# A change to a kernel

A Trainium2 kernel in raw Bass. Each change is traced through the code before it is run; then its result is given, and at the end why.

## The inputs

From the reference program:

~~~python
kernel_name = 'mk_prb_d1_jaxref_r4_88d2cc'
~~~

The reference program's inputs, by name, type and shape:

~~~text
L0_attn_x: float32 [16, 512, 256]
L0_attn_Wq: float32 [256, 256]
L0_attn_Wk: float32 [256, 256]
L0_attn_Wv: float32 [256, 256]
L0_attn_Wo: float32 [256, 256]
L0_attn_qn_w: float32 [16]
L0_attn_kn_w: float32 [16]
L0_ffn_centroids: float32 [8, 256]
L0_ffn_ln_g: float32 [256]
L0_ffn_ln_b: float32 [256]
L0_ffn_w1: float32 [8, 256, 1024]
L0_ffn_b1: float32 [8, 1024]
L0_ffn_w2: float32 [8, 1024, 256]
L0_ffn_b2: float32 [8, 256]
~~~

## The kernel

This version passes the check below. Parts that the changes do not touch are left out, as marked.

~~~python
import numpy as np
import concourse.bass as bass
from concourse import mybir
from contextlib import ExitStack
F32 = mybir.dt.float32
F32R = mybir.dt.float32r
BF16 = mybir.dt.bfloat16
I32 = mybir.dt.int32
U32 = mybir.dt.uint32
ALU = mybir.AluOpType
ACT = mybir.ActivationFunctionType
AX = mybir.AxisListType
B, N, D = 16, 512, 256
H, DH = 16, 16
# ... lines 15 to 17 left out
P = 128
NT = T // P
CH = N // P
KD = D // P
NFC = F // P
LN_EPS = 1e-5
RMS_EPS = float(np.finfo(np.float32).eps)
LOWEST = float(np.finfo(np.float32).min)
SCALE = DH ** -0.5
# ... lines 27 to 41 left out
XRING = 10
XB = 3
# ... lines 44 to 80 left out
    if at == 2 * (B - SCORE_FROM):
        return B - 1
    return SCORE_FROM + at // 2 if at in range(0, 2 * (B - 1 - SCORE_FROM), 2) else None
def routed(at):
    ex, i = divmod(at - ROUTE, ROUNDS)
# ... lines 86 to 91 stand in the diff
    return PERIODS * (nb - 1) + (1, 5)[u]
def back_at(nb, u):
    return squares_at(nb, u) + 2
def attention_and_routing(nc, a, out, k, ctx):
    x_batch = a["x"].rearrange("b (c p) d -> b p c d", p=P)
# ... lines 97 to 101 left out
    def sb2(name, shape, dt, later):
        with nc.sbuf_tensor(name, shape, dt) as first:
# ... lines 104 to 107 left out
    def sem(name):
        return ctx.enter_context(nc.semaphore(name))
    ctx.enter_context(nc.allow_low_precision(reason="counts of at most NT tokens are exact in bfloat16"))
    w_act = {n: [sb2(f"w{n}{i}", [P, KD, D], F32R, ("act", F32)) for i in range(2)] for n in "qk"}
    w = {n: [sb(f"w{n}{i}", [P, KD, D], F32R) for i in range(2)] for n in "vo"}
    for n in "qk":
        w[n] = [first for first, _ in w_act[n]]
    qk_row = sb("qk_row", [P, 2, DH])
    wq_row = sb("wq_row", [P, DH])
    flag_f = sb("flag_f", [1, 1])
    flag = sb("flag", [1, 1], I32)
    eps_rms = sb("eps_rms", [P, 1])
    cent = sb("cent", [P, KD, E])
    centg = sb("centg", [P, KD, 32])
    oc = sb("oc", [P, E])
    xb = [sb(f"xb{i}", [P, CH, D]) for i in range(XB)]
# ... lines 124 to 130 left out
    xT = [sb(f"xT{i}", [P, KD, N]) for i in range(XRING) if not 2 <= i < 6]
# ... lines 132 to 134 left out
    xh = [sb(f"xh{i}", [P, KD, N], F32R) for i in range(2)]
    xl = [sb(f"xl{i}", [P, KD, N], F32R) for i in range(2)]
    raw_nT = [sb2(f"raw{u}", [P, 2, N], F32, ("nT", F32R)) for u in range(2)]
    raw = [first for first, _ in raw_nT]
    sq = sb("sq", [P, 2, N])
    ssq = sb("ssq", [P, 64])
    lg = sb("lg", [P, 64])
    rs = [sb(f"rs{u}", [P, 64]) for u in range(2)]
    full = sb("full", [P, 2, N])
    hi = sb("hi", [P, 2, N], F32R)
    lo = sb("lo", [P, 2, N], F32R)
    stack = {n: [sb(f"st{n}{u}", [P, 4, N], F32R) for u in range(2)] for n in "qk"}
# ... lines 147 to 154 left out
    onf = sb("onf", [P, N])
# ... lines 156 to 163 left out
    ones_h = sb("ones_h", [P, P], BF16)
# ... lines 165 to 175 left out
    zero = sb("zero", [P, NT])
    csum = sb("csum", [P, 1 + NT])
# ... lines 178 to 180 left out
    taken = sb("taken", [P, NT])
    sel_last = sb("sel_last", [P, NT], BF16)
    rank_last = sb("rank_last", [P, NT])
    slot = sb("slot", [P, NT])
# ... lines 185 to 189 left out
    S = [ps(f"S{i}", [P, 2, N]) for i in range(2)]
    pv = ps("pv", [P, N])
    W = [ps(f"W{i}", [P, N]) for i in range(2)]
    R = ps("R", [P, N])
    c_w = {n: sem(f"c_load_{n}") for n in "qkvo"}
# ... lines 195 to 200 stand in the diff
    s_proj, s_raw, s_sq, s_ssq, s_lg, s_rs, s_rk, s_rsq, s_rq, s_full, s_hi, s_lo = (
        sem(f"s_{n}") for n in ("proj", "raw", "sq", "ssq", "lg", "rs", "rk", "rsq", "rq", "full", "hi", "lo"))
    s_part = {(n, part): sem(f"s_part_{n}_{part}") for n in "qk" for part in ("hi", "lo")}
    s_stack = [sem(f"s_stack{u}") for u in range(2)]
    s_vp, s_v, s_qk, s_exp, s_pv, s_oT, s_rden, s_otok, s_on, s_onh, s_onl, s_wo, s_ao = (
        sem(f"s_{n}") for n in ("vp", "v", "qk", "exp", "pv", "oT", "rden", "otok", "on", "onh", "onl", "wo", "ao"))
    s_out = [sem(f"s_out{i}") for i in range(2)]
    g_mm, g_red, g_neg, g_turn, g_shf, g_shh, g_shl, g_out, g_in = (
        sem(f"g_{n}") for n in ("mm", "red", "neg", "turn", "shf", "shh", "shl", "out", "in"))
    r_split, r_key, r_ge, r_pc, r_cnt, r_dg, r_best, r_ch, r_tie, r_sel, r_rank, r_place, r_last, r_eq, r_hot, r_tok, r_order, r_kept = (
# ... lines 211 to 217 stand in the diff
    hot_e = [xb[0][:, i, :].bitcast(BF16).rearrange("p (t q) -> p t q", t=COLS) for i in range(2)]
    word = xb[0][:, 0:2, :].rearrange("p c d -> p (c d)").bitcast(I32)
    part = xb[1][:, 0:2, :].rearrange("p c d -> p (c d)").bitcast(I32)
    low = xb[2][:, 0:2, :].rearrange("p c d -> p (c d)").rearrange("p (e t) -> p e t", e=E)
    high_key, low_key = R[:, 5 * NT:6 * NT], R[:, 6 * NT:7 * NT]
    CONSTS = 8
    def load_x(e, m):
# ... lines 225 to 230 stand in the diff
        e.wait_ge(s_hi if part == "hi" else s_lo, done)
        if nb and part == "hi" and n == "k":
            e.wait_ge(s_stack[u], 192 * nb)
        e.dma_start(parts_dram[u, i, ("hi", "lo").index(part)],
                    (hi if part == "hi" else lo)[:, i, :].bitcast(F32)).then_inc(s_part[n, part], 16)
    def put_parts(e, nb, u):
        for n in "kq":
            put_part(e, nb, u, n, "hi")
            put_part(e, nb, u, n, "lo")
    def stack_rows(e, u, n, part, r):
        src = parts_dram[u, "qk".index(n), part].rearrange("(p e d) n -> e d p n", e=2, d=DH)
        for h in range(2):
            e.dma_start(stack[n][u][64 * h + DH * r:64 * h + DH * (r + 1), :, :].bitcast(F32),
                        src[h]).then_inc(s_stack[u], 16)
    def get_stack(e, nb, u):
        if nb:
            e.wait_ge(s_qk, HS * (nb - 1) + 16 * u + 16)
        half = 16 * (2 * nb + u + 1)
        e.wait_ge(s_part["k", "hi"], half)
        stack_rows(e, u, "k", 0, 0)
        stack_rows(e, u, "k", 0, 2)
        e.wait_ge(s_part["k", "lo"], half)
        stack_rows(e, u, "k", 1, 1)
        e.wait_ge(s_part["q", "hi"], half)
        stack_rows(e, u, "q", 0, 0)
# ... lines 256 to 261 stand in the diff
            e.dma_start(shift_dram[i], sh[i][:, :].bitcast(F32)).then_inc(g_out, 16)
        e.wait_ge(g_out, 32 * (n + 1))
        for i in range(2):
            src = shift_dram[i].rearrange("(p e c) q -> e p (c q)", e=2, c=CH)
            for h in range(2):
                row = 64 * h + 48 + i
# ... lines 268 to 274 stand in the diff
            e.dma_start(dst, src).then_inc(c_const, 16)
# ... lines 276 to 287 stand in the diff
            with e.If(needed > 0):
                shift_sync(e, 2 * b, 0)
            if b:
                put_parts(e, b, 1)
            get_stack(e, b, 1)
            with e.If(needed > 0):
                shift_sync(e, 2 * b + 1, 1)
            if nb < B:
                put_parts(e, nb, 0)
                get_stack(e, nb, 0)
            if b == B - 2:
# ... lines 299 to 321 stand in the diff
                               xT[m % XRING][:, d, :].rearrange("p (c q) -> p c q", c=CH)[:, :, 32 * j:32 * j + 32],
                               start=(d == 0), stop=(d == KD - 1))
# ... lines 324 to 344 stand in the diff
                d, (px, pw) = j // 3, PRODUCTS[j % 3]
                ins = e.matmul(W[i][:, c * D:(c + 1) * D], (xh, xl)[px][nb % 2][:, d, at:at + P], w["v"][pw][:, d, :],
                               start=(j == 0), stop=(j == 5))
        ins.then_inc(s_vp, 1)
    def project_o(e, b, i):
        e.wait_ge(s_onl, 2 * b + 2)
        if b + 2 < B:
            e.wait_ge(s_v, 2 * (b + 2) + i + 1)
        else:
            e.wait_ge(s_ao, 2 * (b - 1) + i + 1)
        for c in range(2):
            at = (2 * i + c) * P
            for j in range(6):
                u, (px, pw) = j // 3, PRODUCTS[j % 3]
                ins = e.matmul(W[i][:, c * D:(c + 1) * D], (onh, onl)[px][:, u, at:at + P], w["o"][pw][:, u, :],
# ... lines 360 to 373 left out
    def weigh(e, t):
        b, u, g, c = t // 16, t // 8 % 2, t // 4 % 2, t % 4
        e.wait_ge(s_exp, 2 * t + 2)
        if t % 16 == 0:
            e.wait_ge(s_v, 2 * b + 2)
# ... lines 379 to 386 left out
    def shift_tensor(e, n, u):
# ... lines 388 to 396 left out
        e.transpose(S[0][0:32, 0, 0:P], mx[:, :, :, :].rearrange("p a b c -> p (a b c)"), k["ident"][:, :]).then_inc(g_turn, 1)
        e.wait_ge(g_shl, n + 1)
        e.wait_ge(g_in, 64 * (n + 1))
    def route_tensor(e, ex, i):
        if i == 0 and ex:
# ... lines 402 to 406 left out
            e.matmul(R[:, 2 * NT:3 * NT], ones_h[:, :], sel[:, :], start=True, stop=True).then_inc(r_rank, 1)
        if ex == E - 1:
            e.matmul(R[:, 3 * NT:4 * NT], below[:, :], sel_last[:, :], start=True, stop=True)
            e.matmul(R[:, 4 * NT:5 * NT], ones_h[:, :], sel_last[:, :], start=True, stop=True).then_inc(r_rank, 1)
        elif i < STEPS:
            e.wait_ge(r_pc, STEPS * ex + i + 1)
            e.matmul(R[:, 0:CAND], ones_h[:, :], part_cnt[:, :], start=True, stop=True).then_inc(r_cnt, 1)
        else:
            e.wait_ge(r_ch, 3 * ex + 3)
            e.matmul(R[:, 0:1], ones_h[:, :], gt_cnt[:, :], start=True, stop=True)
            e.matmul(R[:, NT:2 * NT], below[:, :], eq[:, :], start=True, stop=True)
            e.matmul(R[:, 2 * NT:3 * NT], ones_h[:, :], eq[:, :], start=True, stop=True).then_inc(r_tie, 1)
    def order_tensor(e, i):
        e.wait_ge(r_hot, i + 1)
        e.wait_ge(r_tok, i + 1)
        for t in range(COLS):
            ins = e.matmul(R[:, 0:2 * NT], hot_p[i % HOT][:, t, :], hot_t[i % HOT][:, t, :],
                           start=(i == 0 and t == 0), stop=(i == PERIODS - 1 and t == COLS - 1))
        ins.then_inc(r_order, 1)
    def tensor_program(e, x):
# ... lines 427 to 454 stand in the diff
            for kk in range(PERIODS):
                at = PERIODS * b + kk
                if kk % 4 == 0:
                    with e.If(needed > 0):
                        u = kk // 4
# ... lines 460 to 468 left out
                if scored(at - 3) is not None:
                    score_x(e, scored(at - 3))
# ... lines 471 to 489 left out
                if scored(at - 2) is not None:
                    turn_x(e, scored(at - 2), 1)
# ... lines 492 to 503 left out
        e.wait_ge(x["f_nf"], 2)
        project_o(e, B - 1, 1)
    def evict_xT(e, m, d):
        e.wait_ge(s_turn, 2 * m + d + 1)
        if m >= XRING:
# ... lines 509 to 517 stand in the diff
        if n:
            e.wait_ge(s_rs, n)
# ... lines 520 to 526 stand in the diff
        if b:
            e.wait_ge(s_out[i], 16 * b)
        e.activation(ao[i][:, :, :].rearrange("p c d -> p (c d)"), W[i][:, :], ACT.Copy).then_inc(s_ao, 1)
    def put_out(e, b, i):
        e.wait_ge(s_ao, 2 * b + i + 1)
        e.dma_start(out_batch[b][:, 2 * i:2 * i + 2, :], ao[i][:, :, :]).then_inc(s_out[i], 16)
    def softmax(e, n):
        e.wait_ge(s_qk, n + 1)
        if n >= RING:
# ... lines 536 to 556 stand in the diff
            nb = b + 1
            for kk in range(PERIODS):
                at = PERIODS * b + kk
                if scored(at - 2) is not None:
                    evict_xT(e, scored(at - 2), 0)
                if scored(at - 3) is not None:
                    evict_xT(e, scored(at - 3), 1)
                    if scored(at - 3) + XB < B:
                        load_x(e, scored(at - 3) + XB)
# ... lines 566 to 568 left out
                for u in range(2):
                    if nb < B and squares_at(nb, u) + 1 == at:
                        inverse_rms(e, nb, u)
# ... lines 572 to 578 left out
            evict_o(e, B - 1, i)
            put_out(e, B - 1, i)
    def moments(e, m):
        e.wait_ge(s_x[m % XB], 16 * (m // XB + 1))
# ... lines 583 to 588 stand in the diff
        for c in range(CH):
            ins = e.bn_aggr(mv[m % 2][:, c, :], st[m % 2][:, c, :])
        ins.then_inc(s_mv, 1)
        e.wait_ge(s_mv, m + 1)
        if m >= 2:
            e.wait_ge(s_rstd, m - 1)
        e.tensor_scalar(veps[m % 2][:, :], mv[m % 2][:, :, 1], LN_EPS, None, ALU.add).then_inc(s_ve, 1)
    def norm_x(e, m):
        e.wait_ge(s_rstd, m + 1)
        for c in range(CH):
            ins = e.tensor_scalar(xb[m % XB][:, c, :], xb[m % XB][:, c, :], mv[m % 2][:, c, 0:1], rstd[m % 2][:, c:c + 1],
                                  ALU.subtract, ALU.mult)
        ins.then_inc(s_xn, 1)
    def second_variance(e, m):
        i, n = m % 2, 3 * m
        if m >= 2:
            e.wait_ge(s_rstd2, m - 1)
        e.tensor_tensor(var2[i][:, :], rstd[i][:, :], rstd[i][:, :], ALU.mult).then_inc(s_v2, 1)
        e.wait_ge(s_v2, n + 1)
        e.tensor_tensor(var2[i][:, :], var2[i][:, :], mv[i][:, :, 1], ALU.mult).then_inc(s_v2, 1)
# ... lines 609 to 621 stand in the diff
            e.wait_ge(s_sm, m)
        e.transpose(sT[:, :, :].rearrange("p c e -> p (c e)"), R[:, 0:P]).then_inc(s_sT, 1)
        e.wait_ge(s_sT, m + 1)
        e.wait_ge(s_rstd2, m + 1)
        if m:
            e.wait_ge(s_score, m)
        e.tensor_tensor(sm[:, :, :], sT[:, :, 0:E], rstd2[m % 2][:, :].unsqueeze(2).broadcast_to([P, CH, E]),
                        ALU.mult).then_inc(s_sm, 1)
        e.wait_ge(s_sm, m + 1)
        e.tensor_tensor(scores[:, :, CH * m:CH * (m + 1)].rearrange("p e c -> p c e"), sm[:, :, :],
# ... lines 632 to 638 stand in the diff
    def sum_squares(e, nb, u):
        n = 2 * nb + u
        e.wait_ge(s_sq, 2 * n + 2)
        if n:
            e.wait_ge(s_lg, n)
        e.tensor_reduce(ssq[:, :], sq[:, :, :].rearrange("p n (r d) -> p (n r) d", d=DH), AX.X, ALU.add).then_inc(s_ssq, 1)
    def turn_back(e, nb, u, n):
        done = 2 * nb + u
        if n == "k":
            e.wait_ge(s_rk, done + 1)
        else:
            e.wait_ge(s_rq, done + 1)
        if done:
            e.wait_ge(s_lo, 2 * (done - 1) + (1 if n == "k" else 2))
        i = "qk".index(n)
        e.transpose(full[:, i, :], raw[u][:, i, :]).then_inc(s_full, 1)
    def copy_v(e, nb, i):
        e.wait_ge(s_vp, 2 * nb + i + 1)
        if nb >= 2:
            e.wait_ge(s_pv, 16 * (nb - 1))
        e.tensor_copy(v[nb % 2][:, 2 * i:2 * i + 2, :, 0:DH],
                      W[i][:, :].rearrange("p (c h d) -> p c h d", c=2, h=H)).then_inc(s_v, 1)
    def denominators(e, b, q):
# ... lines 662 to 665 left out
        e.transpose(oT[n % 2][:, :, :].rearrange("p r w -> p (r w)"), pv[:, :]).then_inc(s_oT, 1)
        e.wait_ge(s_oT, n + 1)
        e.reciprocal(rden[n % 2][:, :], oT[n % 2][:, :, DH]).then_inc(s_rden, 1)
    def turn_o(e, b, u):
# ... lines 670 to 673 left out
        e.transpose(onf[:, :], otok[:, :, :].rearrange("p r w -> p (r w)")).then_inc(s_on, 1)
    def shift_vector(e, n):
        for i in range(16):
            p, c = i // 4, i % 4
            e.wait_ge(g_mm, 16 * n + i + 1)
            e.tensor_reduce(mx[:, p, :, c], S[i % 2][:, :, :], AX.X, ALU.max).then_inc(g_red, 1)
        e.wait_ge(g_red, 16 * n + 16)
        e.tensor_scalar(mx[:, :, :, :], mx[:, :, :, :], -1.0, None, ALU.mult).then_inc(g_neg, 1)
        e.wait_ge(g_turn, n + 1)
        e.tensor_copy(shf[:, :], S[0][0:32, 0, 0:P]).then_inc(g_shf, 1)
# ... lines 684 to 686 left out
        e.tensor_tensor(sh[1][:, :], shf[:, :], sh[0][:, :].bitcast(F32), ALU.subtract).then_inc(g_shl, 1)
    def split_scores(e):
# ... lines 689 to 696 left out
        e.tensor_scalar(words, part, UNIT, None, ALU.mult).then_inc(r_split, 1)
# ... lines 698 to 700 left out
    def ask(e, ex, i):
        n = STEPS * ex + i
        if i == 0:
# ... lines 704 to 707 left out
            e.scalar_tensor_tensor(high_key, taken[:, :], TAKEN, scores[:, ex, :], ALU.mult, ALU.add).then_inc(r_key, 1)
            e.memset(best[:, :], START).then_inc(r_key, 1)
            e.wait_ge(r_key, 4 * ex + 2)
        elif i == HIGH_STEPS:
            e.wait_ge(r_best, n)
            e.scalar_tensor_tensor(low_key, high_key, best[:, 0:1], low[:, ex, :], ALU.subtract, ALU.add).then_inc(r_key, 1)
# ... lines 714 to 719 left out
        e.scalar_tensor_tensor(ge[:, :, :], key.unsqueeze(1).broadcast_to([P, CAND, NT]), best[:, 0:1],
                               cand[:, i, :].unsqueeze(2).broadcast_to([P, CAND, NT]), ALU.subtract, ALU.is_ge).then_inc(r_ge, 1)
        e.wait_ge(r_ge, n + 1)
        e.tensor_reduce(part_cnt[:, :], ge[:, :, :], AX.X, ALU.add).then_inc(r_pc, 1)
    def answer(e, ex, i):
        n = STEPS * ex + i
        e.wait_ge(r_cnt, n + 1)
        e.tensor_scalar(gem[:, :], R[:, 0:CAND], float(C), None, ALU.is_ge, ALU.add, accum_out=digit[:, :]).then_inc(r_dg, 1)
        e.wait_ge(r_dg, n + 1)
        e.scalar_tensor_tensor(best[:, :], digit[:, :], STEP[i], best[:, :], ALU.mult, ALU.add).then_inc(r_best, 1)
    def choose(e, ex):
# ... lines 731 to 735 left out
        e.tensor_reduce(gt_cnt[:, :], gt[:, :], AX.X, ALU.add).then_inc(r_ch, 1)
    def choose_ties(e, ex):
        e.wait_ge(r_tie, ex + 1)
        e.tensor_scalar(need[:, :], R[:, 0:1], -1.0, float(C), ALU.mult, ALU.add).then_inc(r_place, 1)
        e.tensor_tensor_scan(csum[:, 1:1 + NT], R[:, 2 * NT:3 * NT], zero[:, :], 0.0, ALU.add, ALU.add).then_inc(r_place, 1)
        e.wait_ge(r_place, 8 * ex + 2)
        e.tensor_tensor(rank[:, :], R[:, NT:2 * NT], csum[:, 0:NT], ALU.add).then_inc(r_place, 1)
        e.wait_ge(r_place, 8 * ex + 3)
        e.scalar_tensor_tensor(tie[:, :], rank[:, :], need[:, 0:1], eq[:, :], ALU.is_lt, ALU.mult).then_inc(r_place, 1)
        e.wait_ge(r_place, 8 * ex + 4)
        e.tensor_tensor(sel[:, :], gt[:, :], tie[:, :], ALU.add).then_inc(r_sel, 1)
        e.wait_ge(r_sel, 2 * ex + 1)
        e.tensor_tensor(taken[:, :], taken[:, :], sel[:, :], ALU.add).then_inc(r_sel, 1)
    def place(e, ex):
# ... lines 750 to 754 left out
        e.tensor_tensor_scan(csum[:, 1:1 + NT], R[:, 2 * NT:3 * NT], zero[:, :], 0.0, ALU.add, ALU.add).then_inc(r_place, 1)
        e.wait_ge(r_place, n + 1)
        e.tensor_tensor(rank[:, :], R[:, NT:2 * NT], csum[:, 0:NT], ALU.add).then_inc(r_place, 1)
        e.wait_ge(r_place, n + 2)
        e.scalar_tensor_tensor(rank[:, :], rank[:, :], float(C * ex), sel[:, :], ALU.add, ALU.mult).then_inc(r_place, 1)
        e.wait_ge(r_place, n + 3)
        e.tensor_tensor(slot[:, :], slot[:, :], rank[:, :], ALU.add).then_inc(r_place, 1)
    def rest(e):
        e.wait_ge(r_sel, 2 * (E - 1))
        e.tensor_scalar(sel_last[:, :], taken[:, :], -1.0, 1.0, ALU.mult, ALU.add).then_inc(r_last, 1)
    def place_rest(e):
        e.wait_ge(r_rank, E)
        e.wait_ge(r_place, 8 * (E - 1))
        e.tensor_tensor_scan(csum[:, 1:1 + NT], R[:, 4 * NT:5 * NT], zero[:, :], 0.0, ALU.add, ALU.add).then_inc(r_last, 1)
        e.wait_ge(r_last, 2)
        e.tensor_tensor(rank_last[:, :], R[:, 3 * NT:4 * NT], csum[:, 0:NT], ALU.add).then_inc(r_last, 1)
        e.wait_ge(r_last, 3)
        e.scalar_tensor_tensor(rank_last[:, :], rank_last[:, :], float(C * (E - 1)), sel_last[:, :], ALU.add, ALU.mult).then_inc(r_last, 1)
        e.wait_ge(r_last, 4)
        e.tensor_tensor(slot_i[:, :], slot[:, :], rank_last[:, :], ALU.add).then_inc(r_last, 1)
# ... lines 775 to 781 left out
    def order_columns(e, i):
# ... lines 783 to 789 left out
        at = slice(COLS * i, COLS * (i + 1))
        e.tensor_tensor(hot_e[i % 2], iota[:, 0:NT].unsqueeze(1).broadcast_to([P, COLS, NT]),
                        slot_t[:, at].unsqueeze(2).broadcast_to([P, COLS, NT]), ALU.is_equal).then_inc(r_eq, 1)
        e.tensor_tensor(hot_p[i % HOT], iota[:, :].unsqueeze(1).broadcast_to([P, COLS, P]),
                        slot_p[:, at].unsqueeze(2).broadcast_to([P, COLS, P]), ALU.is_equal)
        e.wait_ge(r_eq, i + 1)
        e.tensor_scalar(hot_t[i % HOT][:, :, 0:NT], hot_e[i % 2], tokens[:, 0:1], None, ALU.mult).then_inc(r_hot, 1)
    def keep_order(e):
        e.wait_ge(r_order, PERIODS)
        e.tensor_copy(slot[:, :], R[:, 0:NT]).then_inc(r_last, 1)
# ... lines 800 to 853 stand in the diff
            nb = b + 1
            for kk in range(PERIODS):
                at = PERIODS * b + kk
                if kk % 4 == 0:
# ... lines 858 to 928 left out
    def first_power(e, m):
# ... lines 930 to 932 left out
        e.tensor_tensor(rstd[m % 2][:, :], veps[m % 2][:, :], k["half"][:, 0:CH], ALU.pow).then_inc(s_rstd, 1)
    def second_power(e, m):
# ... lines 935 to 937 left out
        e.tensor_tensor(rstd2[m % 2][:, :], var2[m % 2][:, :], k["half"][:, 0:CH], ALU.pow).then_inc(s_rstd2, 1)
    def split_x(e, nb):
        src, i = xT[nb % XRING], nb % 2
        e.wait_ge(s_xT, 2 * nb + 2)
        if nb >= 2:
            e.wait_ge(s_vp, 2 * (nb - 1))
        e.tensor_copy(xh[i][:, :, :], src[:, :, :]).then_inc(s_xh, 1)
        e.wait_ge(s_xh, nb - 1)
        for d in range(KD):
# ... lines 947 to 953 stand in the diff
    def scale_qk(e, nb, u):
        n = 2 * nb + u
        q, kk = (raw[u][:, i, :].rearrange("p (r d) -> p r d", d=DH) for i in range(2))
        e.wait_ge(s_rs, n + 1)
        e.tensor_tensor(kk, kk, rs[u][:, 32:64].unsqueeze(2).broadcast_to([P, 32, DH]), ALU.mult).then_inc(s_rk, 1)
# ... lines 959 to 964 stand in the diff
            done = 2 * half + 2 - i
            e.wait_ge(s_full, done)
            if half:
                e.wait_ge(s_part[n, "hi"], 16 * half)
            e.tensor_copy(hi[:, i, :], full[:, i, :]).then_inc(s_hi, 1)
            e.wait_ge(s_hi, done)
            if half:
                e.wait_ge(s_part[n, "lo"], 16 * half)
            e.tensor_tensor(lo[:, i, :], full[:, i, :], hi[:, i, :].bitcast(F32), ALU.subtract).then_inc(s_lo, 1)
    def divide(e, b, q):
# ... lines 975 to 978 left out
        e.tensor_tensor(otok[:, :, DH * g:DH * (g + 1)], oT[n % 2][:, :, 0:DH],
                        rden[n % 2][:, :].unsqueeze(2).broadcast_to([P, 16, DH]), ALU.mult).then_inc(s_otok, 1)
    def split_o(e, b, u):
# ... lines 982 to 985 left out
        e.tensor_copy(onh[:, u, :], onf[:, :]).then_inc(s_onh, 1)
        e.wait_ge(s_onh, n + 1)
        e.tensor_tensor(onl[:, u, :], onf[:, :], onh[:, u, :].bitcast(F32), ALU.subtract).then_inc(s_onl, 1)
    def order_tokens(e, i):
        e.wait_ge(r_eq, i + 1)
        if i >= HOT:
            e.wait_ge(r_order, i - HOT + 1)
        e.tensor_tensor(hot_t[i % HOT][:, :, NT:2 * NT], hot_e[i % 2],
                        iota[:, COLS * i:COLS * (i + 1)].unsqueeze(2).broadcast_to([P, COLS, NT]), ALU.mult).then_inc(r_tok, 1)
# ... lines 995 to 1019 stand in the diff
        split_qk(e, 0, 1)
        for b in range(B):
            nb = b + 1
            for kk in range(PERIODS):
# ... lines 1024 to 1028 left out
                for m in (nb, nb + 1):
                    for i in range(4):
                        if m < B and qk_at(m, i) + 1 == at:
                            square(e, m, i)
# ... lines 1033 to 1035 left out
                for u in range(2):
                    if nb < B and squares_at(nb, u) + 1 == at:
                        scale_qk(e, nb, u)
# ... lines 1039 to 1062 left out
    tiles = dict(xT=xT, xb=xb, xh=xh, xl=xl, stack=stack, prob=prob, sq=sq, full=full, hi=hi, lo=lo,
# ... lines 1064 to 1067 left out
                 s_xl=s_xl, s_sc=s_sc, s_vp=s_vp, s_ssq=s_ssq, s_lo=s_lo, s_part=s_part, s_exp=s_exp, s_oT=s_oT, s_wo=s_wo,
# ... lines 1069 to 1072 left out
def experts(nc, a, out, k, ctx, t):
    U = 2
# ... lines 1075 to 1080 left out
    def sem(name):
        return ctx.enter_context(nc.semaphore(name))
# ... lines 1083 to 1116 left out
    f_const, f_one = sem("f_const"), sem("f_one")
    f_w1, f_w2, f_w1h, f_w1l, f_w2h, f_w2l = (sem(f"f_{n}") for n in ("w1", "w2", "w1h", "w1l", "w2h", "w2l"))
    f_b2 = [sem(f"f_b2{i}") for i in range(2)]
    f_g = [sem(f"f_g{u}") for u in range(G)]
    f_bn, f_mv, f_std, f_zs, f_zv, f_turn, f_nf, f_nh, f_nl, f_base = (
        sem(f"f_{n}") for n in ("bn", "mv", "std", "zs", "zv", "turn", "nf", "nh", "nl", "base"))
    f_up, f_act, f_hh, f_hv, f_hl, f_dn, f_y = (sem(f"f_{n}") for n in ("up", "act", "hh", "hv", "hl", "dn", "y"))
    f_out = [sem(f"f_out{u}") for u in range(2)]
    def load_w1(e, ex):
        if ex:
            e.wait_ge(f_w1l, SPLITS * ex)
        else:
            e.wait_ge(t["s_xl"], 2 * B)
# ... lines 1130 to 1139 left out
    def load_b2(e, ex):
# ... lines 1141 to 1144 left out
        e.dma_start(b2[ex % 2], a["b2"][ex:ex + 1].broadcast_to([P, D])).then_inc(f_b2[ex % 2], 16)
# ... lines 1146 to 1218 left out
    def round_w1(e, ex, i):
# ... lines 1220 to 1222 left out
        e.activation(piece1(w1[0], i), piece1(w1raw, i), ACT.Copy).then_inc(f_w1h, 1)
    def round_w2(e, ex, i):
# ... lines 1225 to 1230 left out
        e.activation(piece2(w2[0], i), piece2(w2raw, i), ACT.Copy).then_inc(f_w2h, 1)
# ... lines 1232 to 1239 left out
    def affine(e, n, d):
# ... lines 1241 to 1243 left out
        e.activation(nf[:, d, :], turned(n, d)[:, :], ACT.Identity, bias=k["offset"][:, d:d + 1],
                     scale=k["gain"][:, d:d + 1]).then_inc(f_nf, 1)
    def gelu(e, n, fc):
# ... lines 1247 to 1250 left out
        e.activation(act[fc % UP], up[fc % UP], ACT.Gelu_apprx_tanh,
                     bias=b1[:, n // U, fc:fc + 1]).then_inc(f_act, 1)
        if fc % 2:
# ... lines 1254 to 1258 left out
            e.activation(hid[n % 2][0][fc], act[fc % UP], ACT.Copy).then_inc(f_hh, 1)
# ... lines 1260 to 1281 left out
    def split_w1(e, ex, i):
        e.wait_ge(f_w1h, SPLITS * ex + i + 1)
        e.tensor_tensor(piece1(w1[1], i), piece1(w1raw, i), piece1(w1[0], i).bitcast(F32), ALU.subtract).then_inc(f_w1l, 1)
    def split_w2(e, ex, i):
        e.wait_ge(f_w2h, SPLITS * ex + i + 1)
        e.tensor_tensor(piece2(w2[1], i), piece2(w2raw, i), piece2(w2[0], i).bitcast(F32), ALU.subtract).then_inc(f_w2l, 1)
    def moments(e, n, c):
        if c == 0:
            e.wait_ge(f_g[n % G], 16 * CH * (n // G + 1))
            if n:
                e.wait_ge(f_mv, n)
        ins = e.bn_stats(st[:, c, :], g[n % G][:, c, :])
        if c == CH - 1:
            ins.then_inc(f_bn, 1)
# ... lines 1296 to 1311 left out
    def first_affine(e, d):
        e.wait_ge(f_turn, d + 1)
        if d == 0:
            e.wait_ge(t["s_lo"], 4 * B)
        e.tensor_scalar(nf[:, d, :], turned(0, d)[:, :], k["gain"][:, d:d + 1], k["offset"][:, d:d + 1],
                        ALU.mult, ALU.add).then_inc(f_nf, 1)
    def first_w1(e, i):
# ... lines 1319 to 1322 left out
        e.tensor_tensor(piece1(w1[1], i), piece1(w1raw, i), piece1(w1[0], i).bitcast(F32), ALU.subtract).then_inc(f_w1l, 1)
# ... lines 1324 to 1498 left out
~~~

## The check

Each version is built for the chip and then run in the instruction-level simulator with its race detector on. The run must end, and the outputs must be finite and agree with the reference within bounds. A version can fail by a data race, a semaphore race, a deadlock, NaN or inf, wrong values, a read of memory that it has not written, or a refusal by the build. The simulator fills memory that was never written with NaN and refuses most reads of bytes that still belong to an earlier tile.

## Change 1, to the kernel above

~~~diff
--- before.py
+++ after.py
@@ -86,6 +86,8 @@
     return (ex, i) if 0 <= ex < E else (None, None)
 def qk_at(nb, i):
     return PERIODS * (nb - 2) + 6 + i if i < 2 else PERIODS * (nb - 1) + i - 2
+def turn_of(nb, i):
+    return i if nb else i ^ 1
 def v_at(nb, i):
     return PERIODS * (nb - 1) + 2 + i
 def squares_at(nb, u):
@@ -195,6 +197,7 @@
     c_const, c_hi, c_lo, c_wq, c_flag, c_gain, c_offb, c_oc, c_ocs, c_dve, c_pool, c_below, c_pv = (
         sem(f"c_{n}") for n in ("const", "hi", "lo", "wq", "flag", "gain", "offb", "oc", "ocs", "dve", "pool", "below", "pv"))
     c_xh = [sem(f"c_xh{m}") for m in range(2)]
+    c_x0, c_ssq, c_lg, c_rs = (sem(f"c_{n}") for n in ("x0", "ssq", "lg", "rs"))
     s_x = [sem(f"s_x{i}") for i in range(XB)]
     s_bn, s_mv, s_ve, s_rstd, s_v2, s_rstd2, s_xn, s_turn, s_xT, s_sc, s_sT, s_sm, s_score, s_xh, s_xl = (
         sem(f"s_{n}") for n in ("bn", "mv", "ve", "rstd", "v2", "rstd2", "xn", "turn", "xT", "sc", "sT", "sm", "score", "xh", "xl"))
@@ -211,7 +214,7 @@
         sem(f"r_{n}") for n in ("split", "key", "ge", "pc", "cnt", "dg", "best", "ch", "tie", "sel", "rank", "place", "last",
                                 "eq", "hot", "tok", "order", "kept"))
     land = {n: xT[6 + i][:, 0, :].rearrange("p (d f) -> p d f", d=KD) for i, n in enumerate("qkvo")}
-    offb = sq[:, 0, 0:KD * P].rearrange("p (d f) -> p d f", d=KD)
+    offb = onf[:, 0:KD * P].rearrange("p (d f) -> p d f", d=KD)
     hot_p, hot_t = ([xT[8 + i // 2][:, i % 2, :].bitcast(BF16) if j == 0 else xT[6 + i // 2][:, i % 2, :].bitcast(BF16)
                      for i in range(HOT)] for j in range(2))
     hot_p, hot_t = ([h.rearrange("p (t q) -> p t q", t=COLS) for h in hs] for hs in (hot_p, hot_t))
@@ -225,6 +228,9 @@
         if m >= XB:
             e.wait_ge(s_turn, 2 * (m - XB) + 2)
         e.dma_start(xb[m % XB][:, :, :], x_batch[m]).then_inc(s_x[m % XB], 16)
+    def load_first_x(e, half):
+        at = slice(2 * half, 2 * half + 2)
+        e.dma_start(xb[0][:, at, :], x_batch[0][:, at, :]).then_inc((s_x[0], c_x0)[half], 16)
     def put_part(e, nb, u, n, part):
         i = "qk".index(n)
         done = 2 * (2 * nb + u) + (1 if n == "k" else 2)
@@ -256,6 +262,23 @@
         stack_rows(e, u, "q", 0, 1)
         e.wait_ge(s_part["q", "lo"], half)
         stack_rows(e, u, "q", 1, 2)
+    def first_stack(e):
+        put_part(e, 0, 0, "k", "hi")
+        put_part(e, 0, 0, "k", "lo")
+        e.wait_ge(c_pool, 1)
+        e.wait_ge(s_part["k", "hi"], 16)
+        stack_rows(e, 0, "k", 0, 0)
+        stack_rows(e, 0, "k", 0, 2)
+        put_part(e, 0, 0, "q", "hi")
+        e.wait_ge(s_part["k", "lo"], 16)
+        stack_rows(e, 0, "k", 1, 1)
+        put_part(e, 0, 0, "q", "lo")
+        e.wait_ge(c_dve, 1)
+        e.wait_ge(s_part["q", "hi"], 16)
+        stack_rows(e, 0, "q", 0, 0)
+        stack_rows(e, 0, "q", 0, 1)
+        e.wait_ge(s_part["q", "lo"], 16)
+        stack_rows(e, 0, "q", 1, 2)
     def shift_sync(e, n, u):
         e.wait_ge(g_shl, n + 1)
         for i in range(2):
@@ -268,7 +291,7 @@
                 e.dma_start(stack["q"][u][row:row + 1, :, :].bitcast(F32), src[h:h + 1]).then_inc(g_in, 16)
         e.wait_ge(g_in, 64 * (n + 1))
     def sync_program(e, x):
-        load_x(e, 0)
+        load_first_x(e, 0)
         for dst, src in ((k["ident"][:, :], a["ident"]), (cent[:, :, :], a["centroids"]),
                          (k["gain"][:, :], a["ln_g"]), (k["offset"][:, :], a["ln_b"]), (qk_row[:, :, :], a["qk_row"]),
                          (tokens[:, :], a["tokens"]), (cand[:, :, :], a["cand"]), (iota[:, :], a["iota"])):
@@ -276,12 +299,9 @@
         load_x(e, 1)
         e.dma_start(land["o"], a["wo"]).then_inc(c_w["o"], 16)
         load_x(e, 2)
+        first_stack(e)
         e.wait_ge(c_flag, 2)
         needed = e.value_load(flag[0:1, 0:1], min_val=0, max_val=1)
-        e.wait_ge(c_pool, 1)
-        e.wait_ge(c_dve, 1)
-        put_parts(e, 0, 0)
-        get_stack(e, 0, 0)
         put_parts(e, 0, 1)
         for b in range(B):
             nb = b + 1
@@ -299,23 +319,20 @@
                 x["load_first"](e)
     def turn_x(e, m, d):
         e.wait_ge(s_xn, m + 1)
-        if m < 2:
-            if d == 0 and m:
-                e.wait_ge(s_sT, 1)
-            if d and m:
-                e.wait_ge(s_v, 1)
-        elif d:
+        if m >= 2 and d:
             e.wait_ge(s_xT, 2 * m + 1)
-        else:
+        elif m >= 2:
             e.wait_ge(s_sT, m)
-        to = W[0] if d and m < 2 else R
+        to = S[m][:, d, :] if m < 2 else R[:, :]
         for c in range(CH):
             ins = e.transpose(to[:, c * P:(c + 1) * P], xb[m % XB][:, c, d * P:(d + 1) * P], k["ident"][:, :])
         ins.then_inc(s_turn, 1)
     def score_x(e, m):
         e.wait_ge(s_xT, 2 * m + 2)
-        if m < 2:
-            e.wait_ge(c_xh[m], 2)
+        if m == 0:
+            e.wait_ge(c_gain, 2)
+        elif m == 1:
+            e.wait_ge(s_sT, 1)
         for d in range(KD):
             for j in range(4):
                 ins = e.matmul(R[32 * j:32 * j + 32, 0:P], centg[:, d, :],
@@ -324,21 +341,23 @@
         ins.then_inc(s_sc, 1)
     def project_qk(e, nb, i):
         u, n = i // 2, "qk"[i % 2]
-        e.wait_ge(s_xl, 2 * nb + 2)
+        e.wait_ge(s_xl, 1 if nb == 0 else 2 * nb + 2)
         if i >= 2:
-            e.wait_ge(s_raw, 4 * nb + i - 1)
+            e.wait_ge(s_raw, 4 * nb + turn_of(nb, i) - 1)
         elif nb >= 3:
             e.wait_ge(s_ao, 2 * (nb - 3) + i + 1)
         elif nb:
             e.wait_ge(s_v, 2 * (nb - 1) + i + 1)
         for j in range(6):
             d, (pw, px) = j // 3, PRODUCTS[j % 3]
+            if nb == 0 and j == 3:
+                e.wait_ge(s_xl, 2)
             ins = e.matmul(W[i % 2][:, :], w[n][pw][:, d, u * P:(u + 1) * P], (xh, xl)[px][nb % 2][:, d, :],
                            start=(j == 0), stop=(j == 5))
         ins.then_inc(s_proj, 1)
     def project_v(e, nb, i):
         e.wait_ge(s_xl, 2 * nb + 2)
-        e.wait_ge(s_raw, 4 * nb + 3 + i)
+        e.wait_ge(s_raw, 4 * nb + 3 + i if nb else 4)
         for c in range(2):
             at = (2 * i + c) * P
             for j in range(6):
@@ -427,28 +446,31 @@
         e.wait_ge(c_const, 16 * CONSTS)
         turn_x(e, 0, 0)
         turn_x(e, 0, 1)
-        e.wait_ge(c_gain, 2)
+        for i in (1, 0, 3, 2):
+            e.wait_ge(c_hi, 2 - i % 2)
+            e.wait_ge(c_lo, 2 - i % 2)
+            project_qk(e, 0, i)
+        turn_x(e, 1, 0)
+        turn_x(e, 1, 1)
+        e.wait_ge(c_hi, 3)
+        e.wait_ge(c_lo, 3)
+        project_v(e, 0, 0)
+        project_v(e, 0, 1)
         score_x(e, 0)
         e.wait_ge(c_offb, 1)
         e.wait_ge(c_pv, 1)
         for d in range(KD):
             ins = e.matmul(pv[:, 0:E], offb[:, d, :], cent[:, d, :], start=(d == 0), stop=(d == KD - 1))
         ins.then_inc(c_oc, 1)
-        e.wait_ge(c_hi, 2)
-        e.wait_ge(c_lo, 2)
-        for i in range(4):
-            project_qk(e, 0, i)
+        project_qk(e, 1, 0)
+        project_qk(e, 1, 1)
+        score_x(e, 1)
         e.wait_ge(c_hi, 4)
         e.wait_ge(c_lo, 4)
-        project_v(e, 0, 0)
-        project_v(e, 0, 1)
-        turn_x(e, 1, 0)
-        turn_x(e, 1, 1)
-        score_x(e, 1)
-        project_qk(e, 1, 0)
-        project_qk(e, 1, 1)
+        e.wait_ge(c_below, 3)
         e.wait_ge(c_pool, 1)
         e.wait_ge(c_dve, 1)
+        e.wait_ge(c_flag, 2)
         needed = e.value_load(flag[0:1, 0:1], min_val=0, max_val=1)
         for b in range(B):
             nb = b + 1
@@ -509,9 +531,26 @@
             e.wait_ge(s_xl, 2 * (m - XRING) + 2)
         e.activation(xT[m % XRING][:, d, :], R[:, :], ACT.Copy).then_inc(s_xT, 1)
     def round_first(e, m):
-        e.wait_ge(s_turn, 2 * m + 1)
-        e.activation(xT[m][:, 0, :], R[:, :], ACT.Copy).then_inc(s_xT, 1)
-        e.activation(xh[m][:, 0, :], R[:, :], ACT.Copy).then_inc(c_xh[m], 1)
+        for d in range(KD):
+            e.wait_ge(s_turn, 2 * m + d + 1)
+            e.activation(xh[m][:, d, :], S[m][:, d, :], ACT.Copy).then_inc(c_xh[m], 1)
+    def keep_first(e, m):
+        for d in range(KD):
+            e.wait_ge(s_turn, 2 * m + d + 1)
+            e.activation(xT[m][:, d, :], S[m][:, d, :], ACT.Copy).then_inc(s_xT, 1)
+    def first_square(e, n):
+        e.wait_ge(s_raw, 2 - n)
+        e.activation(sq[:, n, :], raw[0][:, n, :], ACT.Square).then_inc(s_sq, 1)
+    def first_inverse_rms(e, n):
+        at = slice(32 * n, 32 * n + 32)
+        summed, logs, done = (c_ssq, c_lg, c_rs) if n else (s_ssq, s_lg, s_rs)
+        e.wait_ge(summed, 1)
+        e.activation(lg[:, at], ssq[:, at], ACT.Ln, bias=eps_rms[:, 0:1], scale=1.0 / DH).then_inc(logs, 1)
+        e.wait_ge(logs, 1)
+        e.activation(rs[0][:, at], lg[:, at], ACT.Exp, scale=-0.5).then_inc(done, 1)
+    def first_round(e, n):
+        e.wait_ge(s_full, 2 - n)
+        e.activation(hi[:, n, :], full[:, n, :], ACT.Copy).then_inc(s_hi, 1)
     def inverse_rms(e, nb, u):
         n = 2 * nb + u
         e.wait_ge(s_ssq, n + 1)
@@ -520,7 +559,7 @@
         e.activation(lg[:, :], ssq[:, :], ACT.Ln, bias=eps_rms[:, 0:1], scale=1.0 / DH).then_inc(s_lg, 1)
         e.wait_ge(s_lg, n + 1)
         if nb:
-            e.wait_ge(s_rsq, n - 1)
+            e.wait_ge(s_rq, n - 1)
         e.activation(rs[u][:, :], lg[:, :], ACT.Exp, scale=-0.5).then_inc(s_rs, 1)
     def evict_o(e, b, i):
         e.wait_ge(s_wo, 2 * b + i + 1)
@@ -536,21 +575,26 @@
             e.wait_ge(s_pv, (n - RING) // 2 + 1)
         e.activation(prob[n % RING][:, :, :], S[n % 2][:, :, :], ACT.Exp).then_inc(s_exp, 1)
     def scalar_program(e, x):
-        for n in "qkv":
+        load_first_x(e, 1)
+        for n in "kqv":
             e.dma_start(land[n], a[f"w{n}"]).then_inc(c_w[n], 16)
         e.preload_act_table_set("natural_log_exp_and_others")
-        for i, n in enumerate("qkv"):
+        for n in "kqv":
             e.wait_ge(c_w[n], 16)
             e.activation(w[n][0][:, :, :], land[n], ACT.Copy).then_inc(c_hi, 1)
         round_first(e, 0)
+        keep_first(e, 0)
         e.wait_ge(c_w["o"], 16)
         e.activation(w["o"][0][:, :, :], land["o"], ACT.Copy).then_inc(c_hi, 1)
-        e.wait_ge(s_turn, 2)
         load_x(e, 3)
-        e.wait_ge(c_dve, 1)
-        inverse_rms(e, 0, 0)
+        first_square(e, 1)
+        first_inverse_rms(e, 1)
+        first_square(e, 0)
+        first_inverse_rms(e, 0)
+        first_round(e, 1)
         round_first(e, 1)
-        e.wait_ge(s_turn, 4)
+        first_round(e, 0)
+        keep_first(e, 1)
         load_x(e, 4)
         inverse_rms(e, 0, 1)
         for b in range(B):
@@ -583,6 +627,8 @@
         if m >= 2:
             e.wait_ge(s_mv, m - 1)
         for c in range(CH):
+            if m == 0 and c == 2:
+                e.wait_ge(c_x0, 16)
             ins = e.bn_stats(st[m % 2][:, c, :], xb[m % XB][:, c, :])
         ins.then_inc(s_bn, 1)
         e.wait_ge(s_bn, m + 1)
@@ -609,13 +655,19 @@
         e.wait_ge(s_v2, n + 2)
         e.tensor_scalar(var2[i][:, :], var2[i][:, :], LN_EPS, None, ALU.add).then_inc(s_v2, 1)
     def split_first(e, m):
-        e.wait_ge(s_turn, 2 * m + 2)
-        e.tensor_copy(xT[m][:, 1, :], W[0][:, :]).then_inc(s_xT, 1)
-        e.tensor_copy(xh[m][:, 1, :], W[0][:, :]).then_inc(c_xh[m], 1)
-        e.wait_ge(s_xT, 2 * m + 2)
-        e.wait_ge(c_xh[m], 2)
         for d in range(KD):
-            e.tensor_tensor(xl[m][:, d, :], xT[m][:, d, :], xh[m][:, d, :].bitcast(F32), ALU.subtract).then_inc(s_xl, 1)
+            e.wait_ge(c_xh[m], d + 1)
+            e.tensor_tensor(xl[m][:, d, :], S[m][:, d, :], xh[m][:, d, :].bitcast(F32), ALU.subtract).then_inc(s_xl, 1)
+    def split_weights(e, n):
+        e.wait_ge(c_hi, "kqvo".index(n) + 1)
+        e.tensor_tensor(w[n][1][:, :, :], land[n], w[n][0][:, :, :].bitcast(F32), ALU.subtract).then_inc(c_lo, 1)
+    def first_sums(e, n):
+        e.wait_ge(s_sq, 2 - n)
+        e.tensor_reduce(ssq[:, 32 * n:32 * n + 32], sq[:, n, :].rearrange("p (r d) -> p r d", d=DH), AX.X,
+                        ALU.add).then_inc(c_ssq if n else s_ssq, 1)
+    def first_rest(e, n):
+        e.wait_ge(s_hi, 2 - n)
+        e.tensor_tensor(lo[:, n, :], full[:, n, :], hi[:, n, :].bitcast(F32), ALU.subtract).then_inc(s_lo, 1)
     def keep_score(e, m):
         e.wait_ge(s_sc, m + 1)
         if m:
@@ -632,7 +684,7 @@
                         oc[:, :].unsqueeze(1).broadcast_to([P, CH, E]), ALU.add).then_inc(s_score, 1)
     def turn_raw(e, nb, i):
         u, n = i // 2, i % 2
-        e.wait_ge(s_proj, 4 * nb + i + 1)
+        e.wait_ge(s_proj, 4 * nb + turn_of(nb, i) + 1)
         if nb:
             e.wait_ge(s_full, 2 * (2 * (nb - 1) + u) + 2)
         e.transpose(raw[u][:, n, :], W[n][:, :]).then_inc(s_raw, 1)
@@ -800,54 +852,56 @@
         e.wait_ge(r_last, 10)
         e.scalar_tensor_tensor(k["order_rows"][:, :], R[:, NT:2 * NT], float(P), slot[:, :], ALU.mult, ALU.add).then_inc(r_kept, 1)
     def vector_program(e, x):
+        for u in range(2):
+            ins = e.memset(stack["q"][u][:, :, :].bitcast(F32), 0.0)
+        ins.then_inc(c_dve, 1)
+        e.memset(pv[:, :], 0.0).then_inc(c_pv, 1)
+        for t, val in ((eps_rms, RMS_EPS), (slot, 0.0), (taken, 0.0), (csum, 0.0), (zero, 0.0), (ones_h, 1.0)):
+            e.memset(t[:, :], val)
+        e.memset(centg[:, :, :], 0.0).then_inc(c_gain, 1)
         moments(e, 0)
-        for i, n in enumerate("qk"):
-            e.wait_ge(c_hi, i + 1)
-            e.tensor_tensor(w[n][1][:, :, :], land[n], w[n][0][:, :, :].bitcast(F32), ALU.subtract).then_inc(c_lo, 1)
+        split_weights(e, "k")
+        split_weights(e, "q")
         norm_x(e, 0)
         e.wait_ge(c_const, 16 * CONSTS)
-        e.memset(centg[:, :, :], 0.0).then_inc(c_gain, 1)
-        e.tensor_copy(offb, k["offset"][:, :].unsqueeze(2).broadcast_to([P, KD, P])).then_inc(c_offb, 1)
+        e.scalar_tensor_tensor(wq_row[:, :], qk_row[:, 0, :], SCALE, qk_row[:, 1, :], ALU.mult, ALU.mult).then_inc(c_wq, 1)
         e.wait_ge(c_gain, 1)
         e.tensor_tensor(centg[:, :, 0:E], cent[:, :, :], k["gain"][:, :].unsqueeze(2).broadcast_to([P, KD, E]),
                         ALU.mult).then_inc(c_gain, 1)
-        e.memset(pv[:, :], 0.0).then_inc(c_pv, 1)
-        split_first(e, 0)
-        e.scalar_tensor_tensor(wq_row[:, :], qk_row[:, 0, :], SCALE, qk_row[:, 1, :], ALU.mult, ALU.mult).then_inc(c_wq, 1)
+        e.tensor_copy(offb, k["offset"][:, :].unsqueeze(2).broadcast_to([P, KD, P])).then_inc(c_offb, 1)
         e.wait_ge(c_wq, 1)
         e.tensor_reduce(flag_f[:, :], wq_row[0:1, :], AX.X, ALU.max, apply_absolute_value=True).then_inc(c_flag, 1)
         e.wait_ge(c_flag, 1)
         e.tensor_scalar(flag[:, :], flag_f[:, :], SAFE_BOUND / DH, None, ALU.is_gt).then_inc(c_flag, 1)
-        for t, val in ((eps_rms, RMS_EPS), (slot, 0.0), (taken, 0.0), (csum, 0.0), (zero, 0.0), (ones_h, 1.0)):
-            e.memset(t[:, :], val)
+        split_first(e, 0)
+        moments(e, 1)
+        turn_raw(e, 0, 1)
+        split_weights(e, "v")
+        first_sums(e, 1)
+        second_variance(e, 0)
         turn_raw(e, 0, 0)
-        e.memset(stack["q"][0][:, :, :].bitcast(F32), 0.0)
-        turn_raw(e, 0, 1)
-        e.memset(stack["q"][1][:, :, :].bitcast(F32), 0.0).then_inc(c_dve, 1)
-        sum_squares(e, 0, 0)
-        second_variance(e, 0)
+        norm_x(e, 1)
+        first_sums(e, 0)
+        turn_back(e, 0, 0, "k")
+        turn_raw(e, 0, 3)
+        first_rest(e, 1)
         turn_raw(e, 0, 2)
-        turn_raw(e, 0, 3)
-        for i, n in enumerate("vo"):
-            e.wait_ge(c_hi, i + 3)
-            e.tensor_tensor(w[n][1][:, :, :], land[n], w[n][0][:, :, :].bitcast(F32), ALU.subtract).then_inc(c_lo, 1)
-        turn_back(e, 0, 0, "k")
+        turn_back(e, 0, 0, "q")
+        first_rest(e, 0)
+        copy_v(e, 0, 0)
+        split_first(e, 1)
+        copy_v(e, 0, 1)
         e.wait_ge(c_oc, 1)
         e.tensor_copy(oc[:, :], pv[:, 0:E]).then_inc(c_ocs, 1)
-        moments(e, 1)
-        turn_back(e, 0, 0, "q")
+        second_variance(e, 1)
         e.wait_ge(c_ocs, 1)
         keep_score(e, 0)
-        copy_v(e, 0, 0)
-        copy_v(e, 0, 1)
-        norm_x(e, 1)
-        split_first(e, 1)
+        sum_squares(e, 0, 1)
+        turn_raw(e, 1, 0)
+        split_weights(e, "o")
+        keep_score(e, 1)
         e.wait_ge(c_flag, 2)
         needed = e.value_load(flag[0:1, 0:1], min_val=0, max_val=1)
-        second_variance(e, 1)
-        sum_squares(e, 0, 1)
-        turn_raw(e, 1, 0)
-        keep_score(e, 1)
         turn_back(e, 0, 1, "k")
         turn_back(e, 0, 1, "q")
         for b in range(B):
@@ -947,7 +1001,7 @@
             e.tensor_tensor(xl[i][:, d, :], src[:, d, :], xh[i][:, d, :].bitcast(F32), ALU.subtract).then_inc(s_xl, 1)
     def square(e, nb, i):
         u, n = i // 2, i % 2
-        e.wait_ge(s_raw, 4 * nb + i + 1)
+        e.wait_ge(s_raw, 4 * nb + turn_of(nb, i) + 1)
         if 2 * nb + u:
             e.wait_ge(s_ssq, 2 * nb + u)
         e.tensor_tensor(sq[:, n, :], raw[u][:, n, :], raw[u][:, n, :], ALU.mult).then_inc(s_sq, 1)
@@ -959,6 +1013,16 @@
         e.tensor_tensor(q, q, rs[u][:, 0:32].unsqueeze(2).broadcast_to([P, 32, DH]), ALU.mult).then_inc(s_rsq, 1)
         e.wait_ge(s_rsq, n + 1)
         e.tensor_tensor(q, q, wq_row[:, :].unsqueeze(1).broadcast_to([P, 32, DH]), ALU.mult).then_inc(s_rq, 1)
+    def first_scale_qk(e):
+        q, kk = (raw[0][:, i, :].rearrange("p (r d) -> p r d", d=DH) for i in range(2))
+        e.wait_ge(c_rs, 1)
+        e.tensor_tensor(kk, kk, rs[0][:, 32:64].unsqueeze(2).broadcast_to([P, 32, DH]), ALU.mult).then_inc(s_rk, 1)
+        e.wait_ge(c_wq, 1)
+        e.wait_ge(s_sq, 2)
+        e.tensor_tensor(q, q, wq_row[:, :].unsqueeze(1).broadcast_to([P, 32, DH]), ALU.mult).then_inc(s_rsq, 1)
+        e.wait_ge(s_rs, 1)
+        e.wait_ge(s_rsq, 1)
+        e.tensor_tensor(q, q, rs[0][:, 0:32].unsqueeze(2).broadcast_to([P, 32, DH]), ALU.mult).then_inc(s_rq, 1)
     def split_qk(e, nb, u):
         half = 2 * nb + u
         for i, n in ((1, "k"), (0, "q")):
@@ -995,25 +1059,22 @@
     def gpsimd_program(e, x):
         e.memset(k["eps_ln"][:, :], LN_EPS)
         e.memset(k["half"][:, :], -0.5).then_inc(c_below, 1)
+        for i in range(2):
+            e.memset(v[i][:, :, :, :], 1.0)
+            ins = e.memset(stack["k"][i][:, :, :].bitcast(F32), 1.0)
+        ins.then_inc(c_pool, 1)
         e.wait_ge(c_below, 1)
         first_power(e, 0)
+        e.wait_ge(s_xn, 1)
         e.memset(below[:, :], 1.0).then_inc(c_below, 1)
         e.wait_ge(c_below, 2)
         e.affine_select(out=below[:, :], in_=below[:, :], compare_op=ALU.is_ge, fill=0.0,
                         base=-1, pattern=[[1, P]], channel_multiplier=-1).then_inc(c_below, 1)
-        for i in range(2):
-            e.memset(v[i][:, :, :, :], 1.0)
-            ins = e.memset(stack["k"][i][:, :, :].bitcast(F32), 1.0)
-        ins.then_inc(c_pool, 1)
-        e.wait_ge(c_wq, 1)
-        square(e, 0, 0)
-        square(e, 0, 1)
-        scale_qk(e, 0, 0)
-        split_qk(e, 0, 0)
         first_power(e, 1)
+        first_scale_qk(e)
         second_power(e, 0)
+        square(e, 0, 3)
         square(e, 0, 2)
-        square(e, 0, 3)
         second_power(e, 1)
         scale_qk(e, 0, 1)
         square(e, 1, 0)
~~~

### Trace

1. Hunks in order.
- `turn_of`: first-batch order 1, 0, 3, 2.
- New semaphores `c_x0, c_ssq, c_lg, c_rs`.
- `offb` moves from `sq` to `onf`.
- `load_first_x` splits x[0] into halves.
- `first_stack` replaces `put_parts`/`get_stack` for (0,0); sync calls it before the flag wait.
- `turn_x` for m < 2 targets `S[m][:, d, :]`; `score_x` gets new waits.
- `project_qk`, `project_v`, `turn_raw`, `square` use the new order.
- Tensor, scalar, vector and gpsimd prologues are reordered. ACT gains `keep_first`, `first_square`, `first_inverse_rms`, `first_round`. DVE gains `split_weights`, `first_sums`, `first_rest`. Pool gains `first_scale_qk`.
- `inverse_rms` waits on `s_rq`.

2. Split load. Half 0 raises `s_x[0]` to 16, half 1 raises `c_x0` to 16. `moments(0)` waits `s_x[0]` 16 before c=0 and `c_x0` 16 before c=2. `load_x(3)` raises `s_x[0]` to 32 = 16*(3//3+1), after `s_turn` 2. The counts agree.

3. `offb` in `onf`: KD*P = 256 of 512 columns. DVE writes it after `c_const`, raising `c_offb`; the tensor engine waits 1. DVE waits `c_oc` 1 before the loop, so a later `turn_o` write to `onf` follows the matmul's read.

4. Weights. ACT rounds in order k, q, v, o, raising `c_hi` 1..4. `"kqvo".index(n) + 1` gives the same order for `c_lo`. Tensor i=1 waits 2-1 = 1 (k), i=0 waits 2 (q), v waits 3, and the wait for 4 stands before the main loop. Each is the right matrix.

5. Projection order. `s_proj` becomes 1 for i=1, 2 for i=0, 3 for i=3, 4 for i=2. `turn_raw` waits `turn_of+1`: 2, 1, 4, 3 for i = 0, 1, 2, 3. Reuse of W[1] by i=3 waits `s_raw` 2-1 = 1, which is turn_raw(0,1); reuse of W[0] by i=2 waits 2, which is turn_raw(0,0). `project_v` waits 4, covering both banks. For nb=1, `turn_of` is i, and project_qk(1,0) waits `s_v` 1, project_qk(1,1) `s_v` 2.

6. S as landing space. `turn_x(0)` fills S[0], one bank per d ([P,2,N] fp32 is two 2 KiB banks). `round_first` reads bank d after `s_turn` 2m+d+1; `split_first` reads it after `c_xh[m]` d+1. Its output `xl` gates project_qk(0,1): `s_xl` 1 for d=0, 2 at j=3. Is a reader unfinished when attention writes S? Tensor has passed `s_xl` 2 and 4 (project_v(0), project_qk(1,0)) and `s_xT` 2 and 4 (score_x(0), score_x(1)) before its loop. All readers are closed.

7. Can ACT and DVE read one S bank together? ACT runs `round_first` d=0, d=1, then `keep_first` d=0, d=1. DVE's d=0 subtraction starts after `c_xh` 1 and may still be running, or start late, while ACT's `keep_first` d=0 reads the same bank. No wait separates them. The Trainium skill's PSUM page says reads against reads also collide on the chip. Both accesses are reads, so no value can change through ordering in a memory model. Whether the detector counts a read pair is not settled by the printed lines; it stays the open risk.

8. R. score_x(0) is now its first writer; it waits `c_gain` 2 for `centg`. score_x(1) waits `s_sT` 1, when DVE has read R. turn_x(2,0) waits `s_sT` 2. No earlier eviction of R remains to be protected.

9. Normalisation for (0,0). ACT: first_square(1) on `s_raw` 1, `s_sq`=1; DVE first_sums(1) raises `c_ssq`; ACT Ln/Exp raise `c_lg`, `c_rs`. Then n=0: `s_raw` 2, `s_sq`=2, `s_ssq`=1, `s_lg`=1, `s_rs`=1. Columns 32:64 and 0:32 are disjoint. `eps_rms` is set earlier on DVE than the `c_ssq` increment ACT waits on. Pool scales k in place after `c_rs`, downstream of `s_sq` 1; q waits `s_sq` 2 first, so ACT's read of raw is over. sum_squares(0,1) waits `s_sq` 4 and `s_lg` 1; ACT passed `c_lg` 1 before issuing that `s_lg`. Could Pool's squares confuse `s_sq`? They wait `s_ssq` 1, after `s_sq` 2.

10. `rs` reuse. For n=2 `inverse_rms` waits `s_rq` 1. In `first_scale_qk` the last read of rs is the `s_rq` multiply, so the altered wait is the one needed; in later `scale_qk` it is merely stronger.

11. hi/lo. ACT first_round: `s_full` 1 then 2, `s_hi` 1 then 2. DVE first_rest: `s_lo` 1 then 2. turn_back(0,1,"k") waits `s_lo` 1 and "q" waits 2 before rewriting `full`. Pool's split_qk(0,1) waits `s_full` 3 and `s_part` 16 before rewriting hi. Pool increments of `s_lo` come behind turn_back, which follows first_rest(0) in DVE's FIFO queue. The increments are ordered.

12. first_stack. Values: k hi on `s_hi` 1, k lo on `s_lo` 1, q on 2. k rows wait `c_pool` 1, q rows `c_dve` 1. Six `stack_rows` of two DMAs give 192 on `s_stack[0]`, as `192 * nb` expects. Destination rows match get_stack.

13. `c_dve` now fires before the memset of `ones_h`. Does tensor read `ones_h` uninitialised? The added `c_flag` 2 on tensor is incremented later on the DVE queue, behind that memset; the flag itself is also covered. `below` is covered by `c_below` 3. Pool's v memset precedes first_power(0), whose `s_rstd` DVE awaits before copy_v.

14. Deadlock walk.
- DVE: norm_x(0) needs Pool first_power(0), which needs only moments(0). Pool's `s_xn` 1 wait follows that power.
- DVE split_first(0) → tensor project 1, 0 → DVE turn_raw(0,1), first_sums(1), fed by ACT first_square(1) after keep_first(0), wo and load_x(3).
- DVE norm_x(1) needs Pool first_power(1), which precedes first_scale_qk.
- DVE first_rest(0) needs ACT first_round(0), behind round_first(1), which needs tensor turn_x(1): after project 3, 2 with `s_raw` 2 and `s_xn` 2, both already given.
- copy_v(0,0) gets `s_vp` 1; split_first(1) gets `c_xh[1]`; tensor reaches the `c_oc` matmul once `s_xT` 2 holds.
- keep_score(0) needs second_power(0), after first_scale_qk; sum_squares(0,1) needs Pool squares 3 and 2 with `s_raw` 4; keep_score(1) needs keep_first(1) and second_power(1).
Every wait has an earlier supplier, so the walk ends in the main loop.

15. Operands: each `xl` subtraction in `split_first` has one PSUM and one SBUF input; Pool touches only SBUF; ACT Copy writes fp32r SBUF as before. The multiplication order for q changes only rounding.

16. Forecast: it passes. The riskiest new access is the use of S as landing space; writes are closed by `s_xl` 4 and `s_xT` 4 before the loop. The remaining risk is the unordered ACT/DVE read pair on one S bank, which alters no value, and would appear as a bank conflict if it counted.

Verdict before the run: it passes the check (chance of passing: 72 in 100).

### Result

The version failed with a data race.

~~~text
PsumBankConflict: PSUM bank conflict (core 0): Activation READ(S0) and the earlier DVE READ(S0) both use PSUM bank 0, partitions 0-31, and nothing orders them: the earlier instruction is DVE instruction #31 and engine Activation is only synchronized with DVE instructions through #25.
Prior Instruction I-13909 : DVE TensorTensor wait:S[c_xh0]>=1 out=[dt.float32r@xl0_set:[[1024, 128], [1, 512]]] in=[dt.float32@S0_set:[[1024, 128], [1, 512]], dt.float32@xh0_set:[[1024, 128], [1, 512]]] op=AluOpType.subtract  update:S[s_xl]++1
Current Instruction I-11064 : ACT Activation wait:S[s_turn]>=1 out=[dt.float32@xT0_set:[[1024, 128], [1, 512]]] in=[dt.float32@S0_set:[[1024, 128], [1, 512]], 0, 1, 0] func=ActivationFunctionType.Copy  update:S[s_xT]++1
~~~

## Trying a fix

Step 7 found this: Activation's I-11064 in `keep_first` and DVE's I-13909 in `split_first` both read S0, bank 0, with ACT synchronized only through DVE #25, short of #31. `keep_first` has to wait for the subtraction's `s_xl`, for both values of m.

~~~diff
--- before.py
+++ after.py
@@ -537,5 +537,5 @@
     def keep_first(e, m):
         for d in range(KD):
-            e.wait_ge(s_turn, 2 * m + d + 1)
+            e.wait_ge(s_xl, 2 * m + d + 1)
             e.activation(xT[m][:, d, :], S[m][:, d, :], ACT.Copy).then_inc(s_xT, 1)
     def first_square(e, n):
~~~

`split_first` raises `s_xl` to 1, 2 for m=0 and 3, 4 for m=1, so each copy follows the DVE read of its bank. `round_first` already passed the replaced `s_turn` counts on ACT. The new risk is a cycle, but `split_first` needs nothing that ACT issues after the matching `keep_first`: `first_round(0)` precedes `keep_first(1)`. A second hidden fault in the reordered prologue remains possible. Chance of passing: 82 in 100.

The patched version passed the check.

The pass confirms that the pair on S0 is now ordered; the patched version was not run on a chip. The patch cures the fault: each copy starts after the subtraction on its own bank. It gives up the overlap of those two reads, so what ACT issues after `keep_first` also waits for DVE's `split_first`. The landing in S and the new projection order stay. No other printed place shows the slip.

## Why change 1 failed

The deciding rule is the one the check enforces and the Trainium skill's PSUM page gives: two engines may not access one bank and quadrant at the same time, reads against reads included. The wait on `s_turn` orders ACT after the transposes only, not after the other reader. Before the change separate banks protected these lines: ACT copied d=0 from R while DVE copied d=1 from `W[0]`.

The results on a chip would be harmed if the reads overlapped: the PSUM page measured ScalarE and VectorE reads on one bank and quadrant raising `PSUM_COLLISION`, with wrong data read. Whether they overlap on a chip in this kernel was not tested.

The trace in hindsight. Step 7 went wrong in its weighing. It found the exact pair and that "No wait separates them", and cited the skill page that read pairs collide. It then set this aside because "no value can change through ordering in a memory model". That sentence holds of such a model, but a bank collision lies outside it: colliding readers mostly get wrong data. Step 16 repeated the error by saying the pair "alters no value", and its forecast of a pass was false.



In the passing kernel DVE subtracted from SBUF, `xT[m][:, d, :]`, after `e.wait_ge(s_xT, 2 * m + 2)`; the change made it subtract from S, which ACT reads as well. The patched version keeps that and adds the missing order.

To carry over. When a change makes a second engine access a PSUM bank, check that semaphore waits, direct or through other engines, order the two engines' accesses to each bank and quadrant, reads against reads included; a shared wait on the producer does not order its consumers.
